# A change to a kernel

A Trainium2 kernel in Tile for eight cores. Each change is traced through the code before it is run; then its result is given, and at the end why.

## The inputs

From the reference program:

~~~python
kernel_name = 'mk_seq_preln_d1_jaxref_r8_b81445'
~~~

The reference program's inputs, by name, type and shape, before any split over the cores:

~~~text
L0_attn_hidden_states: bfloat16 [1, 2048, 128]
L0_attn_Wq: bfloat16 [128, 128]
L0_attn_bq: bfloat16 [128]
L0_attn_Wk: bfloat16 [128, 128]
L0_attn_bk: bfloat16 [128]
L0_attn_Wv: bfloat16 [128, 128]
L0_attn_bv: bfloat16 [128]
L0_attn_Wo: bfloat16 [128, 128]
L0_attn_bo: bfloat16 [128]
L0_attn_rel_W: bfloat16 [3, 256]
L0_attn_rel_b: bfloat16 [3]
L0_attn_logical_bias: bfloat16 [16, 3]
L0_attn_gate_W: bfloat16 [16, 128]
L0_attn_gate_b: bfloat16 [16]
L0_ffn_Wr1: bfloat16 [128, 64]
L0_ffn_br1: bfloat16 [64]
L0_ffn_ln_scale: bfloat16 [64]
L0_ffn_ln_bias: bfloat16 [64]
L0_ffn_Wr2: bfloat16 [64, 8]
L0_ffn_br2: bfloat16 [8]
L0_ffn_W1: bfloat16 [8, 128, 1024]
L0_ffn_b1: bfloat16 [8, 1024]
L0_ffn_W2: bfloat16 [8, 512, 128]
L0_ffn_b2: bfloat16 [8, 128]
~~~

## The kernel

This version passes the check below. Parts that the changes do not touch are left out, as marked.

~~~python
import ml_dtypes
import numpy as np
import concourse.bass as bass
import concourse.tile as tile
from concourse import mybir
A = mybir.AluOpType
F = mybir.ActivationFunctionType
AX = mybir.AxisListType
f32 = mybir.dt.float32
bf = mybir.dt.bfloat16
hf = mybir.dt.float16
u32 = mybir.dt.uint32
GROUPS = [list(range(8))]
H0 = (8, 0)
SHIFT = 55.0
BMAX = 124.0
DCAP = 4.0
ICAP = 64.0
LMIN = 1e-30
def input_shard_spec():
    return {"L0_attn_hidden_states": (None, ("core_a", "core_b", "hbm"), None)}
def _const_tables():
    p = np.arange(128)
    ident = np.eye(128)
    hmask = ((p[:, None] // 8) % 8 == np.repeat(np.arange(8), 32)[None, :]) * 1.0
    delta = (p[:, None] % 32 == np.arange(32)[None, :]) * 1.0
    kk = (p // 32) % 2
    mk = np.stack([kk == 0, kk == 1], 1) * 1.0
    iota = np.tile(np.arange(8), (128, 1))
# ... lines 30 to 42 left out
def kernel(tc: tile.TileContext, ins: dict, outs: list) -> None:
# ... lines 44 to 55 left out
    class InOrder:
        free = False
        def __init__(self, eng):
            self._eng = eng
        def __getattr__(self, name):
            f = getattr(self._eng, name)
            def call(*args, **kw):
                r = f(*args, **kw)
                return r if r is None or InOrder.free else tc.keep_in_program_order(r)
            return call
    def after(inst, prev):
        tc.add_manual_dep(inst.ins, prev.ins.name, mybir.DependencyInfo(mybir.DependencyClass.NoSync, mybir.DependencyReason.DATA), reason="order")
    pe, act, dve, pool, sp_ = InOrder(nc.tensor), InOrder(nc.scalar), InOrder(nc.vector), InOrder(nc.gpsimd), InOrder(nc.sync)
    ld = sp_.dma_start
    with tc.sbuf_pool(name="k", bufs=1) as kp, \
# ... lines 71 to 75 left out
        def T(shape, dt, name):
            return kp.tile(shape, dt, name=name)
        def M(shape, dt, name):
            return psM.tile(shape, dt, name=name, tag="m")
        xo = T([128, 2, 128], bf, "xo")
        ld(out=xo[:], in_=a("hidden_states")[0].rearrange("(p t) d -> p t d", t=2))
        c1 = T([128, 426], hf, "c1")
        ld(out=c1[:], in_=t1[:])
        identh = c1[:, 0:128]
        hmask, delta, iota8 = c1[:, 128:384], c1[:, 384:416], c1[:, 418:426]
        wraw = T([128, 4, 128], bf, "wraw")
        relW = T([3, 256], bf, "relW")
        ld(out=relW[:], in_=a("rel_W"))
        ld(out=wraw[:, 0, :], in_=a("Wk"))
        rb = T([128, 3], bf, "rb")
        ld(out=rb[:], in_=row(a("rel_b")).to_broadcast([128, 3]))
        gW = T([16, 128], bf, "gW")
        ld(out=gW[:], in_=a("gate_W"))
        ld(out=wraw[:, 1, :], in_=a("Wq"))
        gb = T([64, 16], bf, "gb")
        ld(out=gb[:], in_=row(a("gate_b")).to_broadcast([64, 16]))
        bq2 = T([128, 2], bf, "bq2")
        ld(out=bq2[64:128, 0:1], in_=col(a("bq"))[64:128])
        ld(out=bq2[64:128, 1:2], in_=col(a("bq"))[0:64])
        ld(out=wraw[:, 2, :], in_=a("Wv"))
        c2 = T([128, 2, 128], bf, "c2")
        ld(out=c2[:], in_=t2[:])
        lb = T([64, 16, 3], bf, "lb")
        ld(out=lb[:], in_=a("logical_bias").rearrange("(o h) k -> o h k", o=1).to_broadcast([64, 16, 3]))
        bqb = T([128, 128], bf, "bqb")
        ld(out=bqb[:], in_=row(a("bq")).to_broadcast([128, 128]))
        pick = T([128, 4, 2, 64], hf, "pick")
        ld(out=pick[:], in_=t4[:])
# ... lines 109 to 127 left out
        ld(out=wraw[:, 3, :], in_=a("Wo"))
        ld(out=bv[:], in_=col(a("bv")))
        ld(out=bo[:], in_=row(a("bo")).to_broadcast([128, 128]))
        ld(out=wr1[0:1], in_=row(fw("br1")))
        ld(out=wr1[1:128], in_=fw("Wr1")[1:128])
        ld(out=wr1s[0:1], in_=t3[:, 0:64])
        ld(out=wr1s[1:128], in_=fw("Wr1")[0:1].to_broadcast([127, 64]))
        ld(out=wr2[:], in_=fw("Wr2"))
        ld(out=rrow[:], in_=row(fw("br2")).to_broadcast([128, 8]))
        ld(out=lnsb[:, 0:64], in_=row(fw("ln_scale")).to_broadcast([128, 64]))
        ld(out=lnsb[:, 64:128], in_=row(fw("ln_bias")).to_broadcast([128, 64]))
        ld(out=b2r[:], in_=fw("b2"))
# ... lines 140 to 148 left out
        kall = T([64, 8, 512], hf, "kall")
        vall = T([128, 8, 288], hf, "vall")
        NE = 10
        kqa = T([128, 8, 1], f32, "kqa")
# ... lines 153 to 157 left out
        ones32 = T([128, 128], f32, "ones32")
        dve.memset(ones32[:], 1.0)
        identb = T([128, 128], bf, "identb")
        act.copy(out=identb[:], in_=identh)
        id32 = T([128, 128], f32, "id32")
        def rstd(dst, var, eps, n):
            dve.tensor_scalar(out=dst, in0=var, scalar1=eps, scalar2=None, op0=A.add)
            return pool.tensor_tensor(out=dst, in0=dst, in1=mhalf[:, 0:n], op=A.pow)
# ... lines 166 to 174 left out
        after(nc.gpsimd.tensor_copy(out=id32[:], in_=identh), pw0)
        GW = T([128, 22], bf, "GW")
# ... lines 177 to 179 left out
        act.copy(out=GW[:, 0:6].rearrange("p (a b) -> p a b", a=2), in_=pg[:, 0:8].rearrange("p (a b) -> p a b", a=2)[:, :, 0:3])
        wT = T([128, 4, 128], bf, "wT")
# ... lines 182 to 184 left out
        act.copy(out=wT[:, 0], in_=pw[:])
# ... lines 186 to 188 left out
        xnT = T([128, 2, 128], hf, "xnT")
# ... lines 190 to 192 left out
        act.copy(out=xnT[:], in_=pt[:])
        xnf = xnT[:].rearrange("p t i -> p (t i)")
        kT = T([64, 2, 256], hf, "kT")
        ET = T([128, 2, 256], bf, "ET")
# ... lines 197 to 200 left out
        kq = T([128, 2], f32, "kq")
# ... lines 202 to 204 left out
        if True:
# ... lines 206 to 208 left out
            pk = psS.tile([64, 2, 256], f32, name="pk", tag="S")
            for h in range(2):
                pe.matmul(pk[:, h, :], lhsT=wT[:, 0, 8 * H0[h]:8 * H0[h] + 64], rhs=xnf, start=True, stop=True)
            pks = psS.tile([128, 2, 128], f32, name="pks", tag="S")
# ... lines 213 to 223 left out
            dve.tensor_tensor(out=E6[:, 1, :, 7:10], in0=e6s[:, 1], in1=E6[:, 1, :, 4:7], op=A.subtract)
            act.copy(out=kT[:], in_=pk[:])
            act.copy(out=wT[:, 1], in_=pw1[:])
            dve.tensor_tensor(out=e6s[:, 0], in0=pl[:, :, 0:3], in1=rb[:].unsqueeze(1).to_broadcast([128, 2, 3]), op=A.add)
            dve.tensor_tensor(out=e6r[:], in0=e6s[:, 0], in1=e6s[:, 0, :, 0:1].to_broadcast([128, 2, 3]), op=A.subtract)
            dve.tensor_scalar(out=e6d[:, 0], in0=e6r[:], scalar1=ICAP, scalar2=-ICAP, op0=A.min, op1=A.max)
            act.activation(out=E6[:, 0, :, 0:3], in_=e6d[:, 0], func=F.Exp)
            pE = M([128, 2, 2, 128], bf, "pE")
            for s in (1, 0):
                for t in range(2):
                    pe.transpose(pE[:, s, t, :], E6[:, s, t, :], identb[:])
                dve.tensor_copy(out=ET[:, s], in_=pE[:, s].rearrange("p t i -> p (t i)"))
            cc.remote_dma_broadcast_einops(Ej[0:NE], ET[0:NE, 1, :], remote_sem=s2, repeat="R p f -> S p R f")
            cc.remote_dma_broadcast_einops(kall[:], kT[:].rearrange("p h j -> p (h j)"), remote_sem=s1, repeat="R p f -> S p R f")
            lbd = T([64, 16], f32, "lbd")
            D2 = T([64, 16], f32, "D2")
            bq32 = T([128, 2], f32, "bq32")
            pool.tensor_scalar(out=bq32[64:128], in0=bq2[64:128], scalar1=8 ** -0.5, scalar2=None, op0=A.mult)
            for k in range(2):
                rg = slice(32 * k, 32 * k + 32)
                pool.tensor_tensor(out=lbd[rg], in0=lb[rg, :, k], in1=lb[rg, :, 2], op=A.subtract)
            pool.tensor_scalar(out=D2[:], in0=lbd[:], scalar1=DCAP, scalar2=-DCAP, op0=A.min, op1=A.max)
            pool.tensor_scalar(out=D2[:], in0=D2[:], scalar1=0.5, scalar2=None, op0=A.mult)
            Eif = T([128, 2], f32, "Eif")
            dve.tensor_copy(out=Eif[:], in_=E6[:, 0, :, 1])
            ksq = T([128, 32, 8], f32, "ksq")
            act.activation(out=ksq[:], in_=pks[:].rearrange("p t (h d) -> p (t h) d", d=8), func=F.Square)
            act.copy(out=GW[:, 6:22], in_=pgw[:])
            kss = T([128, 32], f32, "kss")
            dve.tensor_reduce(out=kss[:], in_=ksq[:], op=A.add, axis=AX.X)
            dve.tensor_reduce(out=kq[:, 0:1], in_=kss[:], op=A.max, axis=AX.X)
            cc.remote_dma_broadcast_einops(kqa[:], kq[:, 0:1], remote_sem=s4, repeat="R p f -> S p R f")
            pz = M([64, 8, 16], f32, "pz")
            for g in range(8):
                pe.matmul(pz[:, g, :], lhsT=xd[:, g].rearrange("p a i -> p (a i)"), rhs=GW[:, 6:22], start=True, stop=True)
            zg = T([64, 8, 16], f32, "zg")
            dve.tensor_tensor(out=zg[:], in0=pz[:], in1=gb[:].unsqueeze(1).to_broadcast([64, 8, 16]), op=A.add)
            th = T([64, 8, 16], f32, "th")
            act.activation(out=th[:], in_=zg[:], func=F.Tanh, scale=0.5)
            pq = psS.tile([128, 2, 256], f32, name="pq", tag="S")
            for h in range(2):
                pe.matmul(pq[64:128, h, :], lhsT=wT[:, 1, 8 * H0[h]:8 * H0[h] + 64], rhs=xnf, start=True, stop=True)
            pwv = M([128, 128], bf, "pw2")
            pe.transpose(pwv[:], wraw[:, 2, :], identb[:])
            act.copy(out=wT[:, 2], in_=pwv[:])
            cq = T([64, 8, 16], hf, "cq")
            dve.scalar_tensor_tensor(out=cq[:], in0=th[:], scalar=1.0, in1=D2[:].unsqueeze(1).to_broadcast([64, 8, 16]), op0=A.add, op1=A.mult)
            qT = T([128, 2, 256], hf, "qT")
            for h in range(2):
                act.activation(out=qT[64:128, h].rearrange("p (t g i) -> p t g i", t=2, g=4), in_=pq[64:128, h].rearrange("p (t i g) -> p t g i", t=2, g=4),
                               func=F.Identity, bias=bq32[64:128, h:h + 1], scale=8 ** -0.5)
            pv = M([128, 2, 128], f32, "pv")
            for t in range(2):
                pe.matmul(pv[:, t], lhsT=xnT[:, t], rhs=wT[:, 2], start=True, stop=True)
            act.copy(out=v1[:, :, :, 0:8], in_=pv[:].rearrange("p t (h d) -> p t h d", h=16))
            G = T([128, 2, 4, 2, 8, 32], hf, "G")
            def g_q(t, h, eng):
                return eng.tensor_tensor(
                    out=G[64:128, t, :, h],
                    in0=qT[64:128, h, t * 128:(t + 1) * 128].rearrange("p (g i) -> p g i", g=4).unsqueeze(2).to_broadcast([64, 4, 8, 32]),
                    in1=hmask[64:128].rearrange("p (h i) -> p h i", h=8).unsqueeze(1).to_broadcast([64, 4, 8, 32]), op=A.mult)
            def g_d(t, h, eng):
                return eng.tensor_tensor(
                    out=G[0:64, t, :, h],
                    in0=delta[0:64].unsqueeze(1).unsqueeze(1).to_broadcast([64, 4, 8, 32]),
                    in1=cq[:, 4 * t:4 * t + 4, H0[h]:H0[h] + 8].unsqueeze(3).to_broadcast([64, 4, 8, 32]), op=A.mult)
            g_q(0, 0, dve)
            g_d(0, 0, pool)
            cc.remote_dma_broadcast_einops(vall[:], v1[:].rearrange("p t h d -> p (t h d)"), remote_sem=s3, repeat="R p f -> S p R f")
            g_d(0, 1, pool)
            cc.wait_inc(s2, 16, acquire=[Ej[0:NE]])
            cc.wait_inc(s1, 16, acquire=[kall[:]])
            cc.wait_inc(s4, 16, acquire=[kqa[:]])
            cc.wait_inc(s3, 16, acquire=[vall[:]])
        exchange.__exit__(None, None, None)
        R = [T([128, 4, 2, 256], hf, f"R{c}") for c in range(8)]
        Ejb = T([128, 2, 8, 256], bf, "Ejb")
        vxc = lambda c: vall[:, c, :].rearrange("p (t h d) -> p t h d", t=2, h=16)
        def spread(c0, c1_):
            for k in range(2):
                n = 256 * (c1_ - c0)
                ld(out=Ejb[:, k, c0:c1_].rearrange("p c j -> p (c j)"), in_=Ej[k:k + 1, c0:c1_].rearrange("o c j -> o (c j)").unsqueeze(1).to_broadcast([1, 128, n]))
        def rel_mm(t, c):
            pd = M([128, 256], f32, "pd")
            pe.matmul(pd[:], lhsT=ET[:, 0, t * 128:(t + 1) * 128], rhs=Ej[:, c, :], start=True, stop=True)
            return pd
        rcs = {}
        def rel_rec(t, c, pd, js=slice(0, 256)):
            rcs[t, c] = sp.tile([128, 256], f32, name="rc", tag="rc", bufs=3)
            dve.reciprocal(out=rcs[t, c][:, js], in_=pd[:, js])
        def rel_mul(t, c, js=slice(0, 256)):
            rc, n = rcs[t, c], js.stop - js.start
            P = sp.tile([128, 2, 256], hf, name="P", tag="P", bufs=3)
            pool.tensor_tensor(out=P[:, 0, 0:n], in0=rc[:, js], in1=Ejb[:, 0, c, js], op=A.mult)
            dve.scalar_tensor_tensor(out=P[:, 1, 0:n], in0=rc[:, js], scalar=Eif[:, t:t + 1], in1=Ejb[:, 1, c, js], op0=A.mult, op1=A.mult)
            for k in range(2):
                ld(out=R[c][32 * k:32 * k + 32, :, :, js], in_=P[:, k, 0:n].unsqueeze(1).to_broadcast([128, 2, n]))
        def relation(t, c):
            rel_rec(t, c, rel_mm(t, c))
            rel_mul(t, c)
        def keys(c):
            ld(out=R[c][64:128].rearrange("p g h j -> p g (h j)"), in_=kall[:, c, :].unsqueeze(1).to_broadcast([64, 4, 512]))
        mm0 = psA.tile([128, 256], f32, name="mm0", tag="av")
        pe.matmul(mm0[:], lhsT=ET[:, 0, 0:128], rhs=Ej[:, 0, :], start=True, stop=True)
        pb0 = M([128, 2, 256], f32, "pb0")
# ... lines 329 to 332 left out
        rel_rec(0, 0, mm0, slice(0, 128))
        def pick_rows(pr0, P0, gs):
            for g in gs:
                for k in range(2):
                    pe.matmul(pr0[:, g], lhsT=pick[:, g, k], rhs=P0[:, k], start=(k == 0), stop=(k == 1), skip_group_check=True)
        def first_half(j):
            js = slice(128 * j, 128 * j + 128)
            P0 = sp.tile([128, 2, 128], hf, name="P0", tag="P0")
            dve.tensor_tensor(out=P0[:, 0], in0=rcs[0, 0][:, js], in1=pb0[:, 0, js], op=A.mult)
            dve.scalar_tensor_tensor(out=P0[:, 1], in0=rcs[0, 0][:, js], scalar=Eif[:, 0:1], in1=pb0[:, 1, js], op0=A.mult, op1=A.mult)
            return P0
        def first_copy(j, pr0):
            for h in range(2):
                act.copy(out=R[0][0:64, :, h, 128 * j:128 * j + 128], in_=pr0[:])
        pr0 = M([64, 4, 128], f32, "pr0")
        P0 = first_half(0)
        pick_rows(pr0, P0, range(4))
        g_q(0, 1, dve)
        first_copy(0, pr0)
        pr1 = M([64, 4, 128], f32, "pr1")
        mm1 = rel_mm(0, 1)
        rel_rec(0, 0, mm0, slice(128, 256))
        keys(1)
        keys(2)
        spread(3, 8)
        viol = T([128, 8], f32, "viol")
        nc.gpsimd.memset(viol[:], 0.0)
        recs = [T([128, 16], f32, f"rec{t}") for t in range(2)]
        flag = T([1, 1], mybir.dt.int32, "flag")
        kx = T([128, 1], f32, "kx")
        kqm = T([1, 2], f32, "kqm")
        kqp = T([1, 1], f32, "kqp")
        ok = T([128, 1], f32, "ok")
        qb = T([128, 2, 128], f32, "qb")
        qsq = T([128, 2, 128], f32, "qsq")
        qss = T([128, 32], f32, "qss")
        G_ = {}
        def guard0():
            pqs = M([128, 2, 128], f32, "pqs")
            for t in range(2):
                pe.matmul(pqs[:, t], lhsT=xnT[:, t], rhs=wT[:, 1], start=True, stop=True)
            dve.tensor_tensor(out=qb[:], in0=pqs[:], in1=bqb[:].unsqueeze(1).to_broadcast([128, 2, 128]), op=A.add)
            pool.tensor_tensor(out=qsq[:], in0=qb[:], in1=qb[:], op=A.mult)
        def guard1():
            dve.tensor_reduce(out=qss[:], in_=qsq[:].rearrange("p t (h d) -> p (t h) d", d=8), op=A.add, axis=AX.X)
            dve.tensor_reduce(out=kq[:, 1:2], in_=qss[:], op=A.max, axis=AX.X)
            dve.tensor_reduce(out=kx[:], in_=kqa[:, :, 0], op=A.max, axis=AX.X)
        def guard2():
            G_[0] = M([1, 2, 128], f32, "pkq")
            pe.transpose(G_[0][:, 0], kx[:], id32[:])
            pe.transpose(G_[0][:, 1], kq[:, 1:2], id32[:])
            dve.tensor_reduce(out=kqm[:], in_=G_[0][:], op=A.max, axis=AX.X)
            dve.tensor_tensor(out=kqp[:], in0=kqm[:, 0:1], in1=kqm[:, 1:2], op=A.mult)
        def guard3():
            G_[1] = M([128, 1], f32, "pf")
            pe.matmul(G_[1][:], lhsT=ones32[0:1, :], rhs=kqp[:], start=True, stop=True)
            dve.tensor_scalar(out=ok[:], in0=G_[1][:], scalar1=8 * BMAX * BMAX, scalar2=None, op0=A.is_le)
        def check_inputs():
            pool.tensor_scalar(out=viol[:, 0:1], in0=ok[:], scalar1=-1.0, scalar2=1.0, op0=A.mult, op1=A.add)
            ne = T([64, 16], f32, "ne")
            dve.scalar_tensor_tensor(out=ne[:], in0=D2[:], scalar=2.0, in1=lbd[:], op0=A.mult, op1=A.not_equal)
            dve.tensor_reduce(out=viol[0:64, 1:2], in_=ne[:], op=A.max, axis=AX.X)
            rg = T([128, 2, 2], f32, "rg")
            dve.tensor_reduce(out=rg[:, 0], in_=e6r[:], op=A.max, axis=AX.X)
            dve.tensor_reduce(out=rg[:, 1], in_=e6r[:], op=A.min, axis=AX.X)
            dve.tensor_tensor(out=rg[:, 0], in0=rg[:, 0], in1=rg[:, 1], op=A.subtract)
            dve.tensor_scalar(out=viol[:, 2:4], in0=rg[:, 0], scalar1=ICAP, scalar2=None, op0=A.is_gt)
        def check_sums(t):
            big = T([128, 1], f32, f"big{t}")
            dve.tensor_reduce(out=big[:], in_=recs[t][:], op=A.max, axis=AX.X)
            dve.tensor_scalar(out=viol[:, 4 + t:5 + t], in0=big[:], scalar1=1.0 / LMIN, scalar2=None, op0=A.is_gt)
        def params():
            pool.tensor_tensor(out=wr1f[:], in0=wr1[:], in1=wr1s[:], op=A.subtract)
            pool.tensor_copy(out=wr2f[:], in_=wr2[:])
            pool.tensor_copy(out=bvb[:], in_=bv[:].to_broadcast([128, 128]))
        def params_a():
            pw = M([128, 128], bf, "pw3")
            pe.transpose(pw[:], wraw[:, 3, :], identb[:])
            dve.tensor_copy(out=WoT, in_=pw[:])
        def params_b():
            pbo = M([128, 128], f32, "pbo")
            pe.matmul(pbo[:], lhsT=bvb[:], rhs=WoT, start=True, stop=True)
            boe = T([128, 128], f32, "boe")
            dve.tensor_tensor(out=boe[:], in0=pbo[:], in1=bo[:], op=A.add)
            pool.tensor_tensor(out=xob[:], in0=xo[:], in1=boe[:].unsqueeze(1).to_broadcast([128, 2, 128]), op=A.add)
        def load_up0():
            ld(out=W1s[0:1].rearrange("o e f -> o (e f)"), in_=t3[:])
            ld(out=W1r[0:1], in_=fw("b1").rearrange("(o e) f -> o e f", o=1))
        def load_up1(e):
            ld(out=W1r[1:128, e, :], in_=fw("W1")[e, 1:128])
        def load_up2(e):
            ld(out=W1s[1:128, e, :], in_=fw("W1")[e, 0:1].to_broadcast([127, 1024]))
        def sub_up(e):
            pool.tensor_tensor(out=W1[:, e], in0=W1r[:, e], in1=W1s[:, e], op=A.subtract)
        def load_down(e):
            ld(out=W2[:, e], in_=fw("W2")[e].rearrange("(c f) d -> f c d", c=4))
        y = T([128, 2, 128], bf, "y")
        class Ffn:
            def __init__(self, t, av):
                self.t, self.av = t, av
            def tile(self, shape, dt, name):
                return sp.tile(shape, dt, name=name)
            def norm(self):
                rec = recs[self.t]
                dve.reciprocal(out=rec[:], in_=self.av[:, :, 8])
                self.att = self.tile([128, 16, 8], hf, "att")
                dve.tensor_tensor(out=self.att[:], in0=self.av[:, :, 0:8], in1=rec[:].unsqueeze(2).to_broadcast([128, 16, 8]), op=A.mult)
            def att_t(self):
                pa = M([128, 128], hf, "pa")
                pe.transpose(pa[:], self.att[:].rearrange("p h d -> p (h d)"), identh)
                self.attT = self.tile([128, 128], hf, "attT")
                dve.tensor_copy(out=self.attT[:], in_=pa[:])
            def proj(self, meanwhile=lambda: None):
                po = M([128, 128], f32, "po")
                pe.matmul(po[:], lhsT=self.attT[:], rhs=WoT, start=True, stop=True)
                self.x2 = self.tile([128, 128], f32, "x2")
                dve.tensor_tensor(out=self.x2[:], in0=po[:], in1=xob[:, self.t], op=A.add)
                s2 = self.tile([128, 6], f32, "s2")
                m2 = self.tile([128, 2], f32, "m2")
                r2 = self.tile([128, 1], f32, "r2")
# ... lines 453 to 458 left out
            def n_t(self):
                pn = M([128, 128], f32, "pn")
                pe.transpose(pn[:], self.n2[:], id32[:])
                self.nTf = self.tile([128, 128], f32, "nTf")
                self.nT = self.tile([128, 128], hf, "nT")
                dve.tensor_copy(out=self.nT[:], in_=pn[:])
                dve.tensor_copy(out=self.nTf[:], in_=pn[:])
            def half(self, e, half, px):
                for ch in range(4):
                    pe.matmul(px[:, ch, :], lhsT=W1[:, e, half * 512 + ch * 128:half * 512 + (ch + 1) * 128], rhs=self.nT[:], start=(ch == 0), stop=(ch == 3), skip_group_check=True)
                return px
            def router1a(self):
                self.hb = M([128, 64], f32, "ph")
                pe.matmul(self.hb[:], lhsT=self.nTf[:], rhs=wr1f[:], start=True, stop=True)
            def router1b(self):
                s3 = self.tile([128, 6], f32, "s3")
                self.m3 = self.tile([128, 2], f32, "m3_")
                self.r3 = self.tile([128, 1], f32, "r3")
                dve.bn_stats(out=s3[:], in_=self.hb[:])
                dve.bn_aggr(out=self.m3[:], in_=s3[:])
                rstd(self.r3[:], self.m3[:, 1:2], 1e-6, 1)
            def router1c(self):
                h1 = self.tile([128, 64], f32, "h1")
                dve.tensor_scalar(out=h1[:], in0=self.hb[:], scalar1=self.m3[:, 0:1], scalar2=self.r3[:, 0:1], op0=A.subtract, op1=A.mult)
                h2 = self.tile([128, 64], f32, "h2")
                dve.tensor_tensor(out=h2[:], in0=h1[:], in1=lnsb[:, 0:64], op=A.mult)
                self.h3 = self.tile([128, 64], f32, "h3")
                dve.tensor_tensor(out=self.h3[:], in0=h2[:], in1=lnsb[:, 64:128], op=A.add)
            def router_gelu(self):
                self.h4 = self.tile([128, 64], f32, "h4")
                act.activation(out=self.h4[:], in_=self.h3[:], func=F.Gelu_apprx_tanh)
            def router_tanh(self):
                u = self.tile([128, 64], f32, "hu")
                dve.tensor_tensor(out=u[:], in0=self.h3[:], in1=self.h3[:], op=A.mult)
                v = self.tile([128, 64], f32, "hv")
                dve.tensor_scalar(out=v[:], in0=u[:], scalar1=0.044715, scalar2=1.0, op0=A.mult, op1=A.add)
                self.hz = self.tile([128, 64], f32, "hz")
                dve.tensor_tensor(out=self.hz[:], in0=v[:], in1=self.h3[:], op=A.mult)
            def router_tanh1(self):
                self.hth = self.tile([128, 64], f32, "hth")
                act.activation(out=self.hth[:], in_=self.hz[:], func=F.Tanh, scale=0.7978845608028654)
            def router_tanh2(self):
                v = self.tile([128, 64], f32, "hw")
                dve.tensor_scalar(out=v[:], in0=self.hth[:], scalar1=0.5, scalar2=0.5, op0=A.mult, op1=A.add)
                self.h4 = self.tile([128, 64], f32, "h4")
                dve.tensor_tensor(out=self.h4[:], in0=v[:], in1=self.h3[:], op=A.mult)
            def router2a(self):
                pr = M([64, 128], f32, "pr")
                pe.transpose(pr[:], self.h4[:], id32[:])
                hT = self.tile([64, 128], f32, "hT")
                dve.tensor_copy(out=hT[:], in_=pr[:])
                self.hT = hT
            def router2l(self):
                self.plg = M([128, 8], f32, "plg")
                pe.matmul(self.plg[:], lhsT=self.hT[:], rhs=wr2f[:], start=True, stop=True)
            def router2b(self):
                plg = self.plg
                lg = self.tile([128, 8], f32, "lg")
                dve.tensor_tensor(out=lg[:], in0=plg[:], in1=rrow[:], op=A.add)
                t8 = self.tile([128, 8], f32, "t8")
                i8 = self.tile([128, 8], u32, "i8")
                dve.max_with_indices(out_max=t8[:], out_indices=i8[:], in_=lg[:])
                self.i8f = self.tile([128, 2], f32, "i8f")
                dve.tensor_copy(out=self.i8f[:], in_=i8[:, 0:2])
                self.df = self.tile([128, 1], f32, "df")
                dve.tensor_tensor(out=self.df[:], in0=t8[:, 0:1], in1=t8[:, 1:2], op=A.subtract)
            def router_tw(self):
                self.tw = self.tile([128, 1], f32, "tw")
                act.activation(out=self.tw[:], in_=self.df[:], func=F.Tanh, scale=0.5)
            def router3(self, dt=f32):
                ww = self.tile([128, 2], f32, "ww")
                dve.tensor_scalar(out=ww[:, 0:1], in0=self.tw[:], scalar1=0.5, scalar2=0.5, op0=A.mult, op1=A.add)
                dve.tensor_scalar(out=ww[:, 1:2], in0=self.tw[:], scalar1=-0.5, scalar2=0.5, op0=A.mult, op1=A.add)
                ma = self.tile([128, 8], f32, "ma")
                dve.tensor_scalar(out=ma[:], in0=iota8, scalar1=self.i8f[:, 0:1], scalar2=ww[:, 0:1], op0=A.is_equal, op1=A.mult)
                mb = self.tile([128, 8], f32, "mb")
                dve.tensor_scalar(out=mb[:], in0=iota8, scalar1=self.i8f[:, 1:2], scalar2=ww[:, 1:2], op0=A.is_equal, op1=A.mult)
                self.mask = self.tile([128, 8], dt, f"mask{'h' if dt == hf else ''}")
                dve.tensor_tensor(out=self.mask[:], in0=ma[:], in1=mb[:], op=A.add)
                self.acc = self.x2
            def mask_b2(self, cast=dve, copy=dve.tensor_copy):
                mbf = self.tile([128, 8], bf, "mbf")
                cast.tensor_copy(out=mbf[:], in_=self.mask[:])
                pm = M([8, 128], bf, "pm_")
                pe.transpose(pm[:], mbf[:], identb[:])
                self.mT = self.tile([8, 128], bf, "mT")
                copy(out=self.mT[:], in_=pm[:])
            def add_b2(self):
                p2 = M([128, 128], f32, "p2")
                pe.matmul(p2[:], lhsT=self.mT[:], rhs=b2r[:], start=True, stop=True)
                nacc = sp.tile([128, 128], f32, name="acc", tag="acc")
                dve.tensor_tensor(out=nacc[:], in0=p2[:], in1=self.acc[:], op=A.add)
                self.acc = nacc
            def gate(self, e, px, gl):
                gg = sp.tile([128, 4, 128], bf, name="gg", tag="gg", bufs=4)
                dve.tensor_tensor(out=gg[:], in0=px[:], in1=gl[:], op=A.mult)
                return gg
            def down(self, e, gg):
                py = M([128, 128], f32, "py")
                for ch in range(4):
                    pe.matmul(py[:], lhsT=gg[:, ch, :], rhs=W2[:, e, ch, :], start=(ch == 0), stop=(ch == 3))
                return py[:]
            def add(self, e, py):
                last = e == 7
                nacc = None if last else sp.tile([128, 128], f32, name="acc", tag="acc")
                dve.scalar_tensor_tensor(out=y[:, self.t, :] if last else nacc[:], in0=py, scalar=self.mask[:, e:e + 1], in1=self.acc[:], op0=A.mult, op1=A.add)
                self.acc = nacc
        evt = T([128, 8, 256], bf, "ev")
        ev = evt[:]
        def where(n):
            return n // 32, (n % 32) // 2, n % 2
        Sb, Wb, AV = {}, {}, {}
        def score(n):
            t, jt, h = where(n)
            Sb[n] = psS.tile([128, 4, 256], f32, name="S", tag="S")
            for g in range(4):
                pe.matmul(Sb[n][:, g, :], lhsT=R[jt // 2][:, g, h, (jt % 2) * 128:(jt % 2) * 128 + 128],
                          rhs=G[:, t, g, h].rearrange("p h i -> p (h i)"), start=True, stop=True)
        def expo(n):
            Wb[n] = wp.tile([128, 8, 32, 4], bf, name="w")
            act.activation(out=Wb[n][:].rearrange("p h i g -> p g (h i)"), in_=Sb[n][:], func=F.Exp, bias=-SHIFT)
        def accum(n):
            t, jt, h = where(n)
            if n % 32 == 0:
                AV[t] = psA.tile([128, 16, 9], f32, name="av", tag="av")
            for q in range(8):
                pe.matmul(AV[t][:, H0[h] + q, :], lhsT=Wb[n][:, q].rearrange("p i g -> p (i g)"),
                          rhs=vxc(jt // 2)[:, jt % 2, H0[h] + q, :], start=(n % 32 == 0 and q == 0), stop=(jt == 15),
                          skip_group_check=True)
        pending = {}
        def at(n, f):
            pending.setdefault(n, []).append(f)
        for c, n in zip(range(2, 8), (0, 2, 5, 8, 10, 13)):
            at(n, lambda c=c: relation(0, c))
            if c > 2:
                at(n, lambda c=c: keys(c))
        at(10, lambda: spread(0, 1))
        for c, n in zip(range(8), (18, 20, 23, 25, 27, 36, 44, 51)):
            at(n, lambda c=c: relation(1, c))
        for n, f, h, eng in ((14, g_q, 0, dve), (19, g_d, 0, pool), (16, g_q, 1, dve), (22, g_d, 1, pool)):
            at(n, lambda f=f, h=h, eng=eng: f(1, h, eng))
        at(2, params)
        at(8, params_a)
        at(14, params_b)
        at(0, load_up0)
        for e in range(8):
            at(1 + 2 * e, lambda e=e: load_up1(e))
            at(2 + 2 * e, lambda e=e: load_up2(e))
            at((8, 11, 14, 17, 26, 35, 40, 43)[e], lambda e=e: sub_up(e))
            at(33 + 2 * e, lambda e=e: load_down(e))
        f0 = Ffn(0, None)
        def begin0():
            f0.av = AV[0]
            f0.norm()
        at(31, begin0)
        at(33, lambda: check_sums(0))
        at(12, guard0)
        at(17, guard1)
        at(29, guard2)
        at(38, guard3)
        at(56, check_inputs)
        at(33, f0.att_t)
        at(34, f0.proj)
# ... lines 622 to 636 left out
        def up0(e):
            px = f0.half(e, 1, M([128, 4, 128], f32, "px"))
            dve.tensor_copy(out=xs2[:, e], in_=px[:])
        for e, n in enumerate((40, 41, 42, 43, 47, 49, 53, 54)):
            at(n, lambda e=e: up0(e))
        def scale_tokens(f, dst, e0, n):
            pb = M([128, n, 128], f32, "pmb")
            for q in range(n):
                pe.matmul(pb[:, q], lhsT=f.mask[:, e0 + q:e0 + q + 1].to_broadcast([128, 128]), rhs=identh, start=(q == 0), stop=(q == n - 1), skip_group_check=True)
            return lambda: dve.tensor_tensor(out=dst[:, e0:e0 + n], in0=pb[:], in1=f.nT[:].unsqueeze(1).to_broadcast([128, n, 128]), op=A.mult)
        def scale0():
            for fin in [scale_tokens(f0, nTm0, 0, 4), scale_tokens(f0, nTm0, 4, 4)]:
                fin()
        at(54, scale0)
        at(55, lambda: f0.mask_b2(pool))
        def up0a(e):
            px = M([128, 4, 128], f32, "px")
            for ch in range(4):
                pe.matmul(px[:, ch, :], lhsT=W1[:, e, ch * 128:(ch + 1) * 128], rhs=nTm0[:, e], start=(ch == 0), stop=(ch == 3), skip_group_check=True)
            dve.tensor_copy(out=xs1[:, e], in_=px[:])
        for e in range(8):
            at((56, 57, 57, 58, 59, 60, 61, 62)[e], lambda e=e: up0a(e))
        def warm(k, spare=False):
            junk = psA.tile([128, 1, 512], f32, name="junk", tag="av") if spare else M([128, 1, 512], f32, "junk")
            for _ in range(k):
                pe.matmul(junk[:, 0], lhsT=R[7][:, 0, 0, 0:128], rhs=G[:, 1, 0].rearrange("p h x i -> p (h x i)"), start=True, stop=True)
        score(0)
        pick_rows(pr1, first_half(1), range(4))
        rel_rec(0, 1, mm1)
        rel_mul(0, 1)
        score(1)
        for n in range(64):
            expo(n)
            if n == 0:
                first_copy(1, pr1)
            if n + 2 < 64:
                score(n + 2)
# ... lines 674 to 679 left out
        for q in range(2):
            act.activation(out=glb[:, 4 * q:4 * q + 4], in_=xs2[:, 4 * q:4 * q + 4], func=F.Gelu_apprx_tanh)
        def gate0(eng, *es):
            for e in es:
                eng.tensor_tensor(out=xs1[:, e], in0=xs1[:, e], in1=glb[:, e], op=A.mult)
        def down0(*es):
            for e in es:
                for ch in range(4):
                    pe.matmul(py0[:, 0], lhsT=xs1[:, e, ch, :], rhs=W2[:, e, ch, :], start=False, stop=(e == 7 and ch == 3), skip_group_check=True)
# ... lines 689 to 697 left out
        py0 = psA.tile([128, 2, 128], f32, name="py0", tag="av")
# ... lines 699 to 706 left out
        XS, GL = {}, {}
# ... lines 708 to 711 left out
        def up1(k, half, moving):
            XS[half, k] = psS.tile([128, 2, 4, 128], f32, name="xs", tag="S")
            for j in range(2):
                e = 2 * k + j
                for ch in range(4):
                    pe.matmul(XS[half, k][:, j, ch, :], lhsT=W1[:, e, half * 512 + ch * 128:half * 512 + (ch + 1) * 128], rhs=moving(e), start=(ch == 0), stop=(ch == 3), skip_group_check=True)
        def gelu1(k):
            act.activation(out=gl1[:, 2 * k:2 * k + 2], in_=XS[1, k][:], func=F.Gelu_apprx_tanh)
# ... lines 720 to 743 left out
        act.copy(out=flag[:], in_=py0[0:1, 1, 0:1])
        act.copy(out=y[:, 0, :], in_=py0[:, 0])
# ... lines 746 to 757 left out
        for e in range(2):
            nacc = sp.tile([128, 128], f32, name="acc", tag="acc")
            dve.scalar_tensor_tensor(out=nacc[:], in0=pyu[:, e], scalar=m32[:, e:e + 1], in1=acc[:], op0=A.mult, op1=A.add)
            acc = nacc
        pyb = psA.tile([128, 128], f32, name="pyb", tag="av")
        def up1m(k):
            XS[0, k] = []
            for e in (2 * k, 2 * k + 1):
                px = M([128, 4, 128], f32, "px")
                for ch in range(4):
                    pe.matmul(px[:, ch, :], lhsT=W1[:, e, ch * 128:(ch + 1) * 128], rhs=nTm[:, e], start=(ch == 0), stop=(ch == 3), skip_group_check=True)
                XS[0, k].append(px)
        def gate1(k):
            if k == 3:
                for j in range(2):
                    dve.tensor_tensor(out=gg1[:, 2 * k + j], in0=XS[0, k][j][:], in1=gl1[:, 2 * k + j], op=A.mult)
            elif k != 2:
                for j in range(2):
                    dve.tensor_tensor(out=gg1[:, 2 * k + j], in0=XS[0, k][:, j], in1=gl1[:, 2 * k + j], op=A.mult)
            else:
                for j in range(2):
                    act.copy(out=x11[:, 2 * k + j], in_=XS[0, k][:, j])
                for j in range(2):
                    dve.tensor_tensor(out=gg1[:, 2 * k + j], in0=x11[:, 2 * k + j], in1=gl1[:, 2 * k + j], op=A.mult)
        def down1(k):
            for e in (2 * k, 2 * k + 1):
                for ch in range(4):
                    pe.matmul(pyb[:], lhsT=gg1[:, e, ch, :], rhs=W2[:, e, ch, :], start=(e == 2 and ch == 0), stop=(e == 7 and ch == 3))
# ... lines 786 to 795 left out
        def exact():
# ... lines 797 to 812 left out
            L = T([128, 3, 256], f32, "L")
# ... lines 814 to 816 left out
            for t in range(2):
# ... lines 818 to 823 left out
                for c in range(8):
                    pL = psS.tile([128, 4, 256], f32, name="pL", tag="S")
# ... lines 826 to 835 left out
                    for k in range(2):
                        dve.tensor_tensor(out=Px[:, k, 256 * c:256 * c + 256], in0=L[:, k], in1=mL[:], op=A.mult)
                f = Ffn(t, None)
                f.att = f.tile([128, 16, 8], hf, "att")
                for h in range(2):
                    for q in range(8):
                        hd = H0[h] + q
                        dve.tensor_tensor(
                            out=qm[64:128].rearrange("p (i g) -> p i g", g=4),
                            in0=qT[64:128, h, t * 128:(t + 1) * 128].rearrange("p (g i) -> p i g", g=4),
                            in1=hmask[64:128, 32 * q:32 * q + 1].unsqueeze(2).to_broadcast([64, 32, 4]), op=A.mult)
                        for s_ in range(2):
                            pS = psS.tile([128, 4, 256], f32, name="pS", tag="S")
                            for c in range(4):
                                pe.matmul(pS[:, c, :], lhsT=qm[64:128], rhs=R[4 * s_ + c][64:128, 0, h, :], start=True, stop=True)
                            half = slice(1024 * s_, 1024 * s_ + 1024)
                            dve.scalar_tensor_tensor(out=sc[:, half], in0=Px[:, 0, half], scalar=cf[:, 0, hd:hd + 1],
                                                     in1=pS[:].rearrange("p c j -> p (c j)"), op0=A.mult, op1=A.add)
                        dve.scalar_tensor_tensor(out=sc[:], in0=Px[:, 1], scalar=cf[:, 1, hd:hd + 1], in1=sc[:], op0=A.mult, op1=A.add)
                        dve.tensor_reduce(out=mx[:], in_=sc[:], op=A.max, axis=AX.X)
                        dve.tensor_scalar(out=mx[:], in0=mx[:], scalar1=-1.0, scalar2=None, op0=A.mult)
                        act.activation(out=eb[:], in_=sc[:], func=F.Exp, bias=mx[:])
                        for j in range(4):
                            pT = M([128, 4, 128], bf, "pT")
# ... lines 860 to 871 left out
                for e in range(8):
                    glx = f.tile([128, 4, 128], bf, "glx")
# ... lines 874 to 886 left out
~~~

## The check

Each version is built for the chip and then run in the instruction-level simulator with its race detector on. The run must end, and the outputs must be finite and agree with the reference within bounds. A version can fail by a data race, a semaphore race, a deadlock, NaN or inf, wrong values, a read of memory that it has not written, or a refusal by the build. The simulator fills memory that was never written with NaN and refuses most reads of bytes that still belong to an earlier tile. Tile gives a tile its slot at its first write; tiles of one tag take their slots in the order in which the code first writes them, while other ready work may be reordered; a deadlock over slots is found when the kernel is built.

## Change 1, to the kernel above

~~~diff
--- before.py
+++ after.py
@@ -235,6 +235,8 @@
                 dve.tensor_copy(out=ET[:, s], in_=pE[:, s].rearrange("p t i -> p (t i)"))
             cc.remote_dma_broadcast_einops(Ej[0:NE], ET[0:NE, 1, :], remote_sem=s2, repeat="R p f -> S p R f")
             cc.remote_dma_broadcast_einops(kall[:], kT[:].rearrange("p h j -> p (h j)"), remote_sem=s1, repeat="R p f -> S p R f")
+            hm32 = T([128, 8], f32, "hm32")
+            pool.tensor_copy(out=hm32[64:128], in_=hmask[64:128].rearrange("p (h i) -> p h i", h=8)[:, :, 0])
             lbd = T([64, 16], f32, "lbd")
             D2 = T([64, 16], f32, "D2")
             bq32 = T([128, 2], f32, "bq32")
@@ -260,6 +262,13 @@
             dve.tensor_tensor(out=zg[:], in0=pz[:], in1=gb[:].unsqueeze(1).to_broadcast([64, 8, 16]), op=A.add)
             th = T([64, 8, 16], f32, "th")
             act.activation(out=th[:], in_=zg[:], func=F.Tanh, scale=0.5)
+            pqs = psS.tile([128, 2, 128], f32, name="pqs", tag="S")
+            for t in range(2):
+                pe.matmul(pqs[:, t], lhsT=xnT[:, t], rhs=wT[:, 1], start=True, stop=True)
+            qb = T([128, 2, 128], f32, "qb")
+            dve.tensor_tensor(out=qb[:], in0=pqs[:], in1=bqb[:].unsqueeze(1).to_broadcast([128, 2, 128]), op=A.add)
+            qsq = T([128, 32, 8], f32, "qsq")
+            qss = T([128, 32], f32, "qss")
             pq = psS.tile([128, 2, 256], f32, name="pq", tag="S")
             for h in range(2):
                 pe.matmul(pq[64:128, h, :], lhsT=wT[:, 1, 8 * H0[h]:8 * H0[h] + 64], rhs=xnf, start=True, stop=True)
@@ -276,18 +285,22 @@
             for t in range(2):
                 pe.matmul(pv[:, t], lhsT=xnT[:, t], rhs=wT[:, 2], start=True, stop=True)
             act.copy(out=v1[:, :, :, 0:8], in_=pv[:].rearrange("p t (h d) -> p t h d", h=16))
-            G = T([128, 2, 4, 2, 8, 32], hf, "G")
-            def g_q(t, h, eng):
+            act.activation(out=qsq[:], in_=qb[:].rearrange("p t (h d) -> p (t h) d", d=8), func=F.Square)
+            G = T([128, 2, 2, 4, 8, 32], hf, "G")
+            hmf = T([128, 256], hf, "hmf")
+            for q in range(8):
+                act.activation(out=G[64:128, 0, 1, :, q], in_=qT[64:128, 1, 0:128].rearrange("p (g i) -> p g i", g=4), func=F.Copy, scale=hm32[64:128, q:q + 1])
+            def g_q(t, h, eng, mask):
                 return eng.tensor_tensor(
-                    out=G[64:128, t, :, h],
+                    out=G[64:128, t, h],
                     in0=qT[64:128, h, t * 128:(t + 1) * 128].rearrange("p (g i) -> p g i", g=4).unsqueeze(2).to_broadcast([64, 4, 8, 32]),
-                    in1=hmask[64:128].rearrange("p (h i) -> p h i", h=8).unsqueeze(1).to_broadcast([64, 4, 8, 32]), op=A.mult)
+                    in1=mask[64:128].rearrange("p (h i) -> p h i", h=8).unsqueeze(1).to_broadcast([64, 4, 8, 32]), op=A.mult)
             def g_d(t, h, eng):
                 return eng.tensor_tensor(
-                    out=G[0:64, t, :, h],
+                    out=G[0:64, t, h],
                     in0=delta[0:64].unsqueeze(1).unsqueeze(1).to_broadcast([64, 4, 8, 32]),
                     in1=cq[:, 4 * t:4 * t + 4, H0[h]:H0[h] + 8].unsqueeze(3).to_broadcast([64, 4, 8, 32]), op=A.mult)
-            g_q(0, 0, dve)
+            g_q(0, 0, dve, hmask)
             g_d(0, 0, pool)
             cc.remote_dma_broadcast_einops(vall[:], v1[:].rearrange("p t h d -> p (t h d)"), remote_sem=s3, repeat="R p f -> S p R f")
             g_d(0, 1, pool)
@@ -296,7 +309,7 @@
             cc.wait_inc(s4, 16, acquire=[kqa[:]])
             cc.wait_inc(s3, 16, acquire=[vall[:]])
         exchange.__exit__(None, None, None)
-        R = [T([128, 4, 2, 256], hf, f"R{c}") for c in range(8)]
+        R = [T([128, 2, 4, 256] if c == 0 else [128, 4, 2, 256], hf, f"R{c}") for c in range(8)]
         Ejb = T([128, 2, 8, 256], bf, "Ejb")
         vxc = lambda c: vall[:, c, :].rearrange("p (t h d) -> p t h d", t=2, h=16)
         def spread(c0, c1_):
@@ -317,12 +330,26 @@
             pool.tensor_tensor(out=P[:, 0, 0:n], in0=rc[:, js], in1=Ejb[:, 0, c, js], op=A.mult)
             dve.scalar_tensor_tensor(out=P[:, 1, 0:n], in0=rc[:, js], scalar=Eif[:, t:t + 1], in1=Ejb[:, 1, c, js], op0=A.mult, op1=A.mult)
             for k in range(2):
-                ld(out=R[c][32 * k:32 * k + 32, :, :, js], in_=P[:, k, 0:n].unsqueeze(1).to_broadcast([128, 2, n]))
+                if c == 0:
+                    for h in range(2):
+                        ld(out=R[c][32 * k:32 * k + 32, h, :, js], in_=P[:, k, 0:n])
+                else:
+                    ld(out=R[c][32 * k:32 * k + 32, :, :, js], in_=P[:, k, 0:n].unsqueeze(1).to_broadcast([128, 2, n]))
         def relation(t, c):
             rel_rec(t, c, rel_mm(t, c))
             rel_mul(t, c)
         def keys(c):
-            ld(out=R[c][64:128].rearrange("p g h j -> p g (h j)"), in_=kall[:, c, :].unsqueeze(1).to_broadcast([64, 4, 512]))
+            if c > 0:
+                ld(out=R[c][64:128].rearrange("p g h j -> p g (h j)"), in_=kall[:, c, :].unsqueeze(1).to_broadcast([64, 4, 512]))
+                return
+            for h in range(2):
+                ld(out=R[c][64:128, h], in_=kall[:, c, 256 * h:256 * h + 256].unsqueeze(1).to_broadcast([64, 4, 256]))
+        kx = T([128, 1], f32, "kx")
+        kqm = T([1, 2], f32, "kqm")
+        kqp = T([1, 1], f32, "kqp")
+        ok = T([128, 1], f32, "ok")
+        pgu = M([128, 512], f32, "pgu")
+        pkq = pgu[0:1, 0:256].rearrange("p (a b) -> p a b", a=2)
         mm0 = psA.tile([128, 256], f32, name="mm0", tag="av")
         pe.matmul(mm0[:], lhsT=ET[:, 0, 0:128], rhs=Ej[:, 0, :], start=True, stop=True)
         pb0 = M([128, 2, 256], f32, "pb0")
@@ -343,15 +370,25 @@
             return P0
         def first_copy(j, pr0):
             for h in range(2):
-                act.copy(out=R[0][0:64, :, h, 128 * j:128 * j + 128], in_=pr0[:])
+                act.copy(out=R[0][0:64, h, :, 128 * j:128 * j + 128], in_=pr0[:])
+        pj = psS.tile([128, 256], f32, name="pj", tag="S")
+        def early(k):
+            for _ in range(k):
+                pe.matmul(pj[:], lhsT=wT[:, 1], rhs=xnf, start=True, stop=True)
         pr0 = M([64, 4, 128], f32, "pr0")
         P0 = first_half(0)
+        early(5)
         pick_rows(pr0, P0, range(4))
-        g_q(0, 1, dve)
+        dve.tensor_reduce(out=qss[:], in_=qsq[:], op=A.add, axis=AX.X)
+        dve.tensor_reduce(out=kq[:, 1:2], in_=qss[:], op=A.max, axis=AX.X)
+        dve.tensor_reduce(out=kx[:], in_=kqa[:, :, 0], op=A.max, axis=AX.X)
+        pe.transpose(pkq[:, 1], kq[:, 1:2], id32[:])
+        pe.transpose(pkq[:, 0], kx[:], id32[:])
+        early(4)
         first_copy(0, pr0)
-        pr1 = M([64, 4, 128], f32, "pr1")
-        mm1 = rel_mm(0, 1)
         rel_rec(0, 0, mm0, slice(128, 256))
+        dve.tensor_reduce(out=kqm[:], in_=pkq, op=A.max, axis=AX.X)
+        dve.tensor_tensor(out=kqp[:], in0=kqm[:, 0:1], in1=kqm[:, 1:2], op=A.mult)
         keys(1)
         keys(2)
         spread(3, 8)
@@ -359,34 +396,6 @@
         nc.gpsimd.memset(viol[:], 0.0)
         recs = [T([128, 16], f32, f"rec{t}") for t in range(2)]
         flag = T([1, 1], mybir.dt.int32, "flag")
-        kx = T([128, 1], f32, "kx")
-        kqm = T([1, 2], f32, "kqm")
-        kqp = T([1, 1], f32, "kqp")
-        ok = T([128, 1], f32, "ok")
-        qb = T([128, 2, 128], f32, "qb")
-        qsq = T([128, 2, 128], f32, "qsq")
-        qss = T([128, 32], f32, "qss")
-        G_ = {}
-        def guard0():
-            pqs = M([128, 2, 128], f32, "pqs")
-            for t in range(2):
-                pe.matmul(pqs[:, t], lhsT=xnT[:, t], rhs=wT[:, 1], start=True, stop=True)
-            dve.tensor_tensor(out=qb[:], in0=pqs[:], in1=bqb[:].unsqueeze(1).to_broadcast([128, 2, 128]), op=A.add)
-            pool.tensor_tensor(out=qsq[:], in0=qb[:], in1=qb[:], op=A.mult)
-        def guard1():
-            dve.tensor_reduce(out=qss[:], in_=qsq[:].rearrange("p t (h d) -> p (t h) d", d=8), op=A.add, axis=AX.X)
-            dve.tensor_reduce(out=kq[:, 1:2], in_=qss[:], op=A.max, axis=AX.X)
-            dve.tensor_reduce(out=kx[:], in_=kqa[:, :, 0], op=A.max, axis=AX.X)
-        def guard2():
-            G_[0] = M([1, 2, 128], f32, "pkq")
-            pe.transpose(G_[0][:, 0], kx[:], id32[:])
-            pe.transpose(G_[0][:, 1], kq[:, 1:2], id32[:])
-            dve.tensor_reduce(out=kqm[:], in_=G_[0][:], op=A.max, axis=AX.X)
-            dve.tensor_tensor(out=kqp[:], in0=kqm[:, 0:1], in1=kqm[:, 1:2], op=A.mult)
-        def guard3():
-            G_[1] = M([128, 1], f32, "pf")
-            pe.matmul(G_[1][:], lhsT=ones32[0:1, :], rhs=kqp[:], start=True, stop=True)
-            dve.tensor_scalar(out=ok[:], in0=G_[1][:], scalar1=8 * BMAX * BMAX, scalar2=None, op0=A.is_le)
         def check_inputs():
             pool.tensor_scalar(out=viol[:, 0:1], in0=ok[:], scalar1=-1.0, scalar2=1.0, op0=A.mult, op1=A.add)
             ne = T([64, 16], f32, "ne")
@@ -572,11 +581,11 @@
             t, jt, h = where(n)
             Sb[n] = psS.tile([128, 4, 256], f32, name="S", tag="S")
             for g in range(4):
-                pe.matmul(Sb[n][:, g, :], lhsT=R[jt // 2][:, g, h, (jt % 2) * 128:(jt % 2) * 128 + 128],
-                          rhs=G[:, t, g, h].rearrange("p h i -> p (h i)"), start=True, stop=True)
+                pe.matmul(Sb[n][:, g, :], lhsT=(R[0][:, h, g] if jt < 2 else R[jt // 2][:, g, h])[:, (jt % 2) * 128:(jt % 2) * 128 + 128],
+                          rhs=G[:, t, h, g].rearrange("p h i -> p (h i)"), start=True, stop=True)
         def expo(n):
             Wb[n] = wp.tile([128, 8, 32, 4], bf, name="w")
-            act.activation(out=Wb[n][:].rearrange("p h i g -> p g (h i)"), in_=Sb[n][:], func=F.Exp, bias=-SHIFT)
+            act.activation(out=Wb[n][:].rearrange("p h i g -> p g (h i)"), in_=Sb[n][:], func=F.Exp, bias=-SHIFT, scale=ok[:, 0:1] if n <= 6 else 1.0)
         def accum(n):
             t, jt, h = where(n)
             if n % 32 == 0:
@@ -595,7 +604,7 @@
         at(10, lambda: spread(0, 1))
         for c, n in zip(range(8), (18, 20, 23, 25, 27, 36, 44, 51)):
             at(n, lambda c=c: relation(1, c))
-        for n, f, h, eng in ((14, g_q, 0, dve), (19, g_d, 0, pool), (16, g_q, 1, dve), (22, g_d, 1, pool)):
+        for n, f, h, eng in ((14, lambda t, h, e: g_q(t, h, e, hmf), 0, dve), (19, g_d, 0, pool), (16, lambda t, h, e: g_q(t, h, e, hmf), 1, dve), (22, g_d, 1, pool)):
             at(n, lambda f=f, h=h, eng=eng: f(1, h, eng))
         at(2, params)
         at(8, params_a)
@@ -612,10 +621,8 @@
             f0.norm()
         at(31, begin0)
         at(33, lambda: check_sums(0))
-        at(12, guard0)
-        at(17, guard1)
-        at(29, guard2)
-        at(38, guard3)
+        at(4, lambda: dve.tensor_scalar(out=G[64:128, 0], in0=G[64:128, 0], scalar1=ok[64:128, 0:1], scalar2=None, op0=A.mult))
+        at(10, lambda: dve.tensor_scalar(out=hmf[64:128], in0=hmask[64:128], scalar1=ok[64:128, 0:1], scalar2=None, op0=A.mult))
         at(56, check_inputs)
         at(33, f0.att_t)
         at(34, f0.proj)
@@ -659,9 +666,14 @@
         def warm(k, spare=False):
             junk = psA.tile([128, 1, 512], f32, name="junk", tag="av") if spare else M([128, 1, 512], f32, "junk")
             for _ in range(k):
-                pe.matmul(junk[:, 0], lhsT=R[7][:, 0, 0, 0:128], rhs=G[:, 1, 0].rearrange("p h x i -> p (h x i)"), start=True, stop=True)
+                pe.matmul(junk[:, 0], lhsT=R[7][:, 0, 0, 0:128], rhs=G[:, 1, 0, 0:2].rearrange("p h x i -> p (h x i)"), start=True, stop=True)
         score(0)
-        pick_rows(pr1, first_half(1), range(4))
+        pe.matmul(pgu[:, 256:257], lhsT=ones32[0:1, :], rhs=kqp[:], start=True, stop=True)
+        P0 = first_half(1)
+        dve.tensor_scalar(out=ok[:], in0=pgu[:, 256:257], scalar1=8 * BMAX * BMAX, scalar2=None, op0=A.is_le)
+        pr1 = M([64, 4, 128], f32, "pr1")
+        pick_rows(pr1, P0, range(4))
+        mm1 = rel_mm(0, 1)
         rel_rec(0, 1, mm1)
         rel_mul(0, 1)
         score(1)
@@ -847,7 +859,7 @@
                         for s_ in range(2):
                             pS = psS.tile([128, 4, 256], f32, name="pS", tag="S")
                             for c in range(4):
-                                pe.matmul(pS[:, c, :], lhsT=qm[64:128], rhs=R[4 * s_ + c][64:128, 0, h, :], start=True, stop=True)
+                                pe.matmul(pS[:, c, :], lhsT=qm[64:128], rhs=(R[c][64:128, h, 0] if 4 * s_ + c == 0 else R[4 * s_ + c][64:128, 0, h, :]), start=True, stop=True)
                             half = slice(1024 * s_, 1024 * s_ + 1024)
                             dve.scalar_tensor_tensor(out=sc[:, half], in0=Px[:, 0, half], scalar=cf[:, 0, hd:hd + 1],
                                                      in1=pS[:].rearrange("p c j -> p (c j)"), op0=A.mult, op1=A.add)
~~~

### Trace

1. Diff inventory, in order.
 - `hm32` [128,8] f32: new; Pool writes rows 64:128.
 - `pqs` moves to psS tag "S", ahead of `pq`; `qb`, `qsq` (now [128,32,8]) and `qss` are made earlier.
 - `qsq` is squared on ACT. `G` becomes [p,t,h,g,8,32]. `hmf` is new (512 B a row). Eight ACT copies fill `G[64:128,0,1]`. `g_q` takes a mask.
 - `R[0]` becomes [128,h,g,j]; `rel_mul`, `keys`, `first_copy`, `score` and `exact` follow it.
 - `kx`, `kqm`, `kqp`, `ok` move up; `pgu` is one psM bank replacing "pkq" and "pf".
 - `pj` (tag "S") takes nine throwaway matmuls. The guard reductions and transposes move before the loop.
 - `pr1` and `mm1` move after `score(0)`, order swapped.
 - `expo` for n<=6 takes `scale=ok`; at 4 `G[64:128,0]` is scaled by `ok`; at 10 `hmf` is made. `warm` slices `G` anew.

2. `hm32`. It reads `hmask[64:128]` as [64,8,32] at i=0, giving [64,8] of 0 or 1. The readers are `scale=hm32[64:128, q:q + 1]`, so only written rows are read. Pool touches SBUF only. The ACT copies are traced later, so a RAW dependency is recorded.

3. ACT copies into `G`. For q=0, 4 and 7 the output `G[64:128, 0, 1, :, q]` is [64,4,32] and the input `qT[64:128, 1, 0:128]` as (g i) is [64,4,32]. The old `g_q(0, 1, dve)` multiplied the same values by `hmask[p, 32q+i]`, which is constant over i. Is a pointer scale legal on ACT? The Trainium skill's ScalarE page gives scale as an immediate or a [128,1] per-partition operand, and lists Copy among the engine's operations; it does not say that Copy refuses a pointer scale. Multiplying fp16 values by 1 or 0 is exact.

4. `G` coverage for t=0: h=0 q-rows by DVE, h=1 q-rows by ACT, rows 0:64 by `g_d(0,0)` and `g_d(0,1)` on Pool. For t=1: q-rows at 14 and 16, d-rows at 19 and 22. `score` reads `G[:, t, h, g]` as 8*32 = 256 columns, matching the 256 of `Sb[n][:, g, :]`. The first t=1 score is n=32, traced in trip 30, after all four writes. `warm` takes `G[:, 1, 0, 0:2]`: 2*8*32 = 512 columns, and needs only the h=0 half. Fewer writers are needed there than before.

5. `R[0]`. `first_copy` writes `R[0][0:64, h, :, 128j:128j+128]`, [64,4,128], from `pr0` [64,4,128]. `keys(0)` writes `R[0][64:128, h]`, [64,4,256], from `kall[:, 0, 256h:256h+256]`; kall's 512 is (h j), so the halves match. `relation(1,0)` sends `P[:, k]` [128,256] into [32,4,256]: partition p goes to row p//4, g = p%4, as the old [32,4,2,256] order did. `score` with jt<2 reads `R[0][:, h, g]`; n=0..3 and 32..35 are jt 0 and 1. The last printed reader, in `exact`, takes `R[c][64:128, h, 0]` when 4*s_+c is 0. Lines 329 to 332 and parts of `exact` are left out.

6. `relation(1,0)` at 18 overwrites rows 0:64 after the reads by scores 0 to 3, and score 32 comes later. Tile's WAR and RAW tracking orders these DMAs. Closed.

7. psS slots; the pool's size is left out. Take two. `pk` is released by the `kT` copy and `pks` by its one reader, `ksq`. `pqs` takes the first slot and is released by `qb`; `pq` takes the second, released by the two `qT` activations. `pj` takes pqs's slot, S0 takes pq's, and S1 takes pj's after `early(4)`. Every release depends only on earlier work. `pj` has no reader, but its matmuls are finished writers.

8. psM slots with two, the least under which `pb0` and `pr0` coexisted in the passing code. First-write order is pb0, pr0, pgu, pr1, mm1. `pgu` is named early but first written by the `pkq[:, 1]` transpose. Can that transpose block its own release? It needs pr0's slot, freed by `first_copy(0)` on ACT. That copy is traced after the transposes but needs only `pick_rows(pr0)`, earlier on PE, so ACT can proceed. `pr1` needs pb0's slot, last read by `first_half(1)`, which precedes it. `mm1` needs pgu's slot, freed by the `ok` compare. `relation(0,2)` at trip 0 then needs pr1's or mm1's slot, freed by `first_copy(1)` or `rel_rec(0,1)`. No cycle.

9. Queue order across engines. PE: pick_rows(pr0), transposes, early(4), score(0), pgu matmul, pick_rows(pr1). DVE: qss, kq, kx, second `rel_rec`, kqm, kqp, first_half(1), ok. The transposes need kq and kx (earlier DVE); kqm needs the transposes; the pgu matmul needs kqp; ok needs that matmul. ACT's `expo(0)` waits for ok. All edges run forward.

10. `pgu` contents. The transposes fill `[0:1, 0:256]`; kqm reads exactly that. The matmul with `start=True` writes column 256. The PSUM page says first_mm clears bits over the bank and not data, and this matmul follows kqm through kqp anyway. Column 256 is read after its write on all 128 partitions.

11. Does the earlier write of `kq[:, 1:2]` race with the broadcast of `kq[:, 0:1]`? The bytes are disjoint, 0:4 against 4:8. `kqa` is read after `wait_inc(s4, 16, acquire=[kqa[:]])`, so no unreceived data is read.

12. `rcs[0, 0]` is a fresh tile at each `rel_rec`. `first_half(0)` reads columns 0:128 of the first before it is replaced; `first_half(1)` reads 128:256 of the second, written by `slice(128, 256)`. Names agree with bytes.

13. The `ok` factor. At trip 4 the loop has issued score(6), and the pending list can run no earlier than the left-out lines after it; `expo` scales n<=6 and later scores use the scaled `G`. For inputs in range ok is 1.0, so exp(1.0*S-55) is unchanged. `hmf` rows 64:128 are written at 10 and read at 14 and 16. The WAR of the `G` scaling against scores 0 to 6 is a tracked dependency.

14. Operand form of `tensor_scalar` on `G[64:128, 0]`: [64,2,4,8,32]. Four free dims are written, but they are contiguous, 2048 elements a row. The Trainium skill's SBUF page describes operands by a 4-D tensor layout. The same start partition serves `ok[64:128]`. There is one tensor input, so the two-input quadrant hazard does not arise.

15. Removed guards: their four `at` calls go together with their tiles, and `check_inputs` at 56 still finds `ok` written. SBUF growth is hm32 and hmf, some hundreds of bytes a partition; the total cannot be formed.

16. Weighing: no fault followed from a step. The riskiest new access is pgu's first write while pb0 and pr0 hold slots, closed by `act.copy(out=R[0][0:64, h, :, 128 * j:128 * j + 128], in_=pr0[:])`, which needs only earlier matmuls. What remains is builder legality of the ACT copies and of the wide scaling. The forecast is a pass.

Verdict before the run: it passes the check (chance of passing: 77 in 100).

### Result

The version passed the check.

## Why change 1 passed

A near version produced NaN or inf:

~~~text
concourse.bass_interp.WorkerFailure: Worker process crashed during simulation: 1 (exit code 1), 4 (exit code 1), 5 (exit code 1), 7 (exit code 1), 8 (exit code 1)
Worker 1 raised bass_rust.NonfiniteError: dt.float32@S_381_set:[[1024, 128], [1, 1024]]_acted has 2247 nonfinite elements, 1.714324951171875%
(The other workers' errors are in this exception's `raised`, and on stderr.)
~~~

From that version to this one (the hunks that bear on the fault; 7 others are left out):

~~~diff
--- before.py
+++ after.py
@@ -13,6 +13,6 @@
 GROUPS = [list(range(8))]
 H0 = (8, 0)
-SHIFT = -80.0
-BMAX = 1.0
+SHIFT = 55.0
+BMAX = 124.0
 DCAP = 4.0
 ICAP = 64.0
@@ -360,32 +397,4 @@
         recs = [T([128, 16], f32, f"rec{t}") for t in range(2)]
         flag = T([1, 1], mybir.dt.int32, "flag")
-        kx = T([128, 1], f32, "kx")
-        kqm = T([1, 2], f32, "kqm")
-        kqp = T([1, 1], f32, "kqp")
-        ok = T([128, 1], f32, "ok")
-        qb = T([128, 2, 128], f32, "qb")
-        qsq = T([128, 2, 128], f32, "qsq")
-        qss = T([128, 32], f32, "qss")
-        G_ = {}
-        def guard0():
-            pqs = M([128, 2, 128], f32, "pqs")
-            for t in range(2):
-                pe.matmul(pqs[:, t], lhsT=xnT[:, t], rhs=wT[:, 1], start=True, stop=True)
-            dve.tensor_tensor(out=qb[:], in0=pqs[:], in1=bqb[:].unsqueeze(1).to_broadcast([128, 2, 128]), op=A.add)
-            pool.tensor_tensor(out=qsq[:], in0=qb[:], in1=qb[:], op=A.mult)
-        def guard1():
-            dve.tensor_reduce(out=qss[:], in_=qsq[:].rearrange("p t (h d) -> p (t h) d", d=8), op=A.add, axis=AX.X)
-            dve.tensor_reduce(out=kq[:, 1:2], in_=qss[:], op=A.max, axis=AX.X)
-            dve.tensor_reduce(out=kx[:], in_=kqa[:, :, 0], op=A.max, axis=AX.X)
-        def guard2():
-            G_[0] = M([1, 2, 128], f32, "pkq")
-            pe.transpose(G_[0][:, 0], kx[:], id32[:])
-            pe.transpose(G_[0][:, 1], kq[:, 1:2], id32[:])
-            dve.tensor_reduce(out=kqm[:], in_=G_[0][:], op=A.max, axis=AX.X)
-            dve.tensor_tensor(out=kqp[:], in0=kqm[:, 0:1], in1=kqm[:, 1:2], op=A.mult)
-        def guard3():
-            G_[1] = M([128, 1], f32, "pf")
-            pe.matmul(G_[1][:], lhsT=ones32[0:1, :], rhs=kqp[:], start=True, stop=True)
-            dve.tensor_scalar(out=ok[:], in0=G_[1][:], scalar1=8 * BMAX * BMAX, scalar2=None, op0=A.is_le)
         def check_inputs():
             pool.tensor_scalar(out=viol[:, 0:1], in0=ok[:], scalar1=-1.0, scalar2=1.0, op0=A.mult, op1=A.add)
@@ -573,9 +582,9 @@
             Sb[n] = psS.tile([128, 4, 256], f32, name="S", tag="S")
             for g in range(4):
-                pe.matmul(Sb[n][:, g, :], lhsT=R[jt // 2][:, g, h, (jt % 2) * 128:(jt % 2) * 128 + 128],
-                          rhs=G[:, t, g, h].rearrange("p h i -> p (h i)"), start=True, stop=True)
+                pe.matmul(Sb[n][:, g, :], lhsT=(R[0][:, h, g] if jt < 2 else R[jt // 2][:, g, h])[:, (jt % 2) * 128:(jt % 2) * 128 + 128],
+                          rhs=G[:, t, h, g].rearrange("p h i -> p (h i)"), start=True, stop=True)
         def expo(n):
             Wb[n] = wp.tile([128, 8, 32, 4], bf, name="w")
-            act.activation(out=Wb[n][:].rearrange("p h i g -> p g (h i)"), in_=Sb[n][:], func=F.Exp, bias=-SHIFT)
+            act.activation(out=Wb[n][:].rearrange("p h i g -> p g (h i)"), in_=Sb[n][:], func=F.Exp, bias=-SHIFT, scale=ok[:, 0:1] if n <= 6 else 1.0)
         def accum(n):
             t, jt, h = where(n)
@@ -596,5 +605,5 @@
         for c, n in zip(range(8), (18, 20, 23, 25, 27, 36, 44, 51)):
             at(n, lambda c=c: relation(1, c))
-        for n, f, h, eng in ((14, g_q, 0, dve), (19, g_d, 0, pool), (16, g_q, 1, dve), (22, g_d, 1, pool)):
+        for n, f, h, eng in ((14, lambda t, h, e: g_q(t, h, e, hmf), 0, dve), (19, g_d, 0, pool), (16, lambda t, h, e: g_q(t, h, e, hmf), 1, dve), (22, g_d, 1, pool)):
             at(n, lambda f=f, h=h, eng=eng: f(1, h, eng))
         at(2, params)
@@ -613,8 +622,6 @@
         at(31, begin0)
         at(33, lambda: check_sums(0))
-        at(12, guard0)
-        at(17, guard1)
-        at(29, guard2)
-        at(38, guard3)
+        at(4, lambda: dve.tensor_scalar(out=G[64:128, 0], in0=G[64:128, 0], scalar1=ok[64:128, 0:1], scalar2=None, op0=A.mult))
+        at(10, lambda: dve.tensor_scalar(out=hmf[64:128], in0=hmask[64:128], scalar1=ok[64:128, 0:1], scalar2=None, op0=A.mult))
         at(56, check_inputs)
         at(33, f0.att_t)
@@ -660,7 +667,12 @@
             junk = psA.tile([128, 1, 512], f32, name="junk", tag="av") if spare else M([128, 1, 512], f32, "junk")
             for _ in range(k):
-                pe.matmul(junk[:, 0], lhsT=R[7][:, 0, 0, 0:128], rhs=G[:, 1, 0].rearrange("p h x i -> p (h x i)"), start=True, stop=True)
+                pe.matmul(junk[:, 0], lhsT=R[7][:, 0, 0, 0:128], rhs=G[:, 1, 0, 0:2].rearrange("p h x i -> p (h x i)"), start=True, stop=True)
         score(0)
-        pick_rows(pr1, first_half(1), range(4))
+        pe.matmul(pgu[:, 256:257], lhsT=ones32[0:1, :], rhs=kqp[:], start=True, stop=True)
+        P0 = first_half(1)
+        dve.tensor_scalar(out=ok[:], in0=pgu[:, 256:257], scalar1=8 * BMAX * BMAX, scalar2=None, op0=A.is_le)
+        pr1 = M([64, 4, 128], f32, "pr1")
+        pick_rows(pr1, P0, range(4))
+        mm1 = rel_mm(0, 1)
         rel_rec(0, 1, mm1)
         rel_mul(0, 1)
~~~

The easiest break is the exponential: every score in the loop goes through `func=F.Exp, bias=-SHIFT`, and fp32 exp overflows just above 88.7.

With `SHIFT = 55.0` and `BMAX = 124.0`, the guard `8 * BMAX * BMAX` bounds the query-key part by 124. `cq` adds at most 2 × 2 = 4, so the exponent is at most 73. This rule comes from the code.

The near version has bias +80 and `BMAX = 1.0`. Its bound, 1 + 4 + 80 = 85, holds only if the guard holds, but there no exponential reads `ok`, and `at(38, guard3)` computes it only after dozens of them have used raw scores. A score above about 8.7 then gives inf. The message fits: it names an activated fp32 array `S_381` of 128 × 1024, the name and size of the `S` tile that `expo` reads, and 2247 of its 131072 elements (1.714 %) are nonfinite.

In this version `ok` exists before `expo(0)`. `scale=ok[:, 0:1] if n <= 6 else 1.0` zeroes the first seven scores. The scaling at trip 4 and `hmf` zero the query rows for the rest. A failed guard therefore leaves exponents of at most 4 - `SHIFT`. The old kernel passed without this because its bias of -55 kept the test's exponents below the overflow; it does not lower the scores themselves. Not run: this version with the guard failing, or the new gating with the near version's constants.

On a chip. No chip run of this version is shown, and a pass in the simulator leaves that open.

The trace in hindsight. The forecast was right. Step 13 bears on it most: `score(6)` is issued at trip 4, so `n <= 6` covers every score that may precede the scaling of `G`, and `hmf` covers t=1. It stopped at "For inputs in range ok is 1.0" and never formed the bound 124 + 4 - 55 = 73, nor what a failed guard does, which is the risk that the near run exposes. Steps 7 and 8 guessed two slots for the psS and psM pools; those lines are left out. Step 13 also leaned on the unseen loop lines. The pass settles, for the build and simulator, the pointer scale on the ACT copies, the operand form doubted in step 14, and the slot order.

To carry over. When a guard that bounds an exponential moves or its constants change, add shift, bound and extra terms against fp32 overflow. Then check that every exponential issued before the verdict stays finite if the guard fails.
